# A change to a kernel

A Trainium2 kernel in raw Bass for eight cores. Each change is traced through the code before it is run; then its result is given, and at the end why.

## The inputs

The reference program's inputs, by name, type and shape, before any split over the cores:

~~~text
L0_attn_x: float32 [16, 2048, 1024]
L0_attn_past_kv: float32 [16, 64, 64]
L0_attn_W_qkv: float32 [1024, 3072]
L0_attn_gn_weight: float32 [16]
L0_attn_gn_bias: float32 [16]
L0_ffn_Wq: float32 [1024, 2560]
L0_ffn_Wkv: float32 [1024, 5120]
L0_ffn_Ws: float32 [1024, 40]
L0_ffn_Wd: float32 [1024, 40]
L0_ffn_Wo: float32 [64, 5120]
~~~

## The kernel

This version passes the check below. Parts that the changes do not touch are left out, as marked.

~~~python
import numpy as np
import ml_dtypes
import concourse.bass as bass
import concourse.mybir as mybir
from concourse.alu_op_type import AluOpType as OP
from concourse.bass_utils import run_bass_kernel_spmd
from contextlib import ExitStack
F32 = mybir.dt.float32
BF16 = mybir.dt.bfloat16
AF = mybir.ActivationFunctionType
AX = mybir.AxisListType
NB = 2
T = 2048
C = 1024
NT = 16
NCT = 8
NH = 16
NP = 8
EF = 5
NPF = 4
NPAIR = 8
EPS = 1e-5
MARGIN = 1.01
CHUNKS = (
    ((0, 0, 512),),
    ((0, 512, 640), (1, 0, 384)),
    ((1, 384, 640), (2, 0, 256)),
    ((2, 256, 640), (3, 0, 128)),
    ((3, 128, 640),),
)
SEMS = (
    "c0", "const", "tp", "xe", "pkvz", "pkvd", "pkv", "mbz", "wsd", "whl", "wlow", "dg0", "dg1",
    "idb", "xl0", "xl1", "xl2", "xl3", "bs", "lst", "lnl", "rstd", "nrs", "nmr", "nrm", "th0", "th1", "tl0", "tl1",
    "wB0", "wB1", "pj", "qk", "vv", "qg", "kt", "kd", "st", "sm", "um", "rec", "mb", "ro", "re", "rs", "rst0", "rst1",
    "gnv", "gnr", "gna", "gnw", "rrl", "tm", "xb", "x1", "xst0", "xst1", "xst2", "hic", "lo", "lge", "gc", "gat",
    "wF0", "wF1", "wF2", "gt", "gq", "ac", "su", "qt0", "qt1", "sq", "mx", "nq", "gm", "ga", "gd", "bc", "vo",
    "sg", "ex", "pv", "rl", "oe", "wo", "woz", "zp", "ze", "zq", "zr", "xr0", "xr1", "xr2", "xr3", "xr4", "yv", "yo0", "yo1", "yo2", "yo3",
    "yo4",
)
GROUPS = tuple((kind, w) for kind in range(3) for w in range(4))
LAST = tuple((1, w) for w in range(4)) + ((0, 0),) + tuple((2, w) for w in range(4)) + ((0, 1), (0, 2), (0, 3))
def groups(A):
    return LAST if A == NPAIR - 1 else GROUPS
def heads(A):
    return [r for r, (kind, _) in enumerate(groups(A)) if kind < 2]
def bounds(A):
    return {4: A, 9: A + 1, 10: A + 2, 11: A + 3} if A == NPAIR - 1 else {7: A}
def places(A):
    return 15 if A == NPAIR - 1 else 12
def make_consts():
    c = {}
    c["c_identb"] = np.eye(128, dtype=np.float32).astype(ml_dtypes.bfloat16)
    gamma = 1.0 - 2.0 ** (-5.0 - np.arange(NH, dtype=np.float64))
    s = np.arange(128, dtype=np.float64)
    dm = np.zeros((128, NH, 128), np.float64)
    for h in range(NH):
        diff = s[None, :] - s[:, None]
        dm[:, h, :] = np.where(diff >= 0, np.power(gamma[h], np.maximum(diff, 0.0)), 0.0)
    c["c_dmask"] = dm.reshape(128, NH * 128).astype(np.float32)
    gq = np.zeros((128, NP, 128), np.float64)
    g128 = np.zeros((128, NP), np.float64)
    for p in range(NP):
        for hh in range(2):
            gq[64 * hh:64 * hh + 64, p, :] = np.power(gamma[2 * p + hh], s + 1.0)[None, :]
            g128[64 * hh:64 * hh + 64, p] = gamma[2 * p + hh] ** 128
    c["c_gq"] = gq.reshape(128, NP * 128).astype(np.float32)
    c["c_g128"] = g128.astype(np.float32)
    c["c_kdec"] = np.power(gamma[None, :], 127.0 - s[:, None]).astype(np.float32)
    c["c_mean"] = np.full((128, 128), 1.0 / 128.0, np.float32)
    two = np.zeros((2, 130), np.float32)
    two[:, 0:128] = 1.0
    two[0, 128] = -1.0
    two[1, 129] = -1.0
    c["c_two"] = two
    cc = np.zeros((128, 8), np.float32)
    cc[:, 0] = EPS
    cc[:, 1] = 1e-30
    cc[:, 2] = np.log(0.125 * MARGIN)
    cc[:, 3:8] = np.arange(5)[None, :]
    c["c_cols"] = cc
    return c
def order(b):
    for i in range(NT + 2 if b == 0 else 0):
        yield "masked", 2 * i
        if i >= 2:
            yield "rows", 2 * (i - 2)
        yield "masked", 2 * i + 1
        if i >= 2:
            yield "rows", 2 * (i - 2) + 1
        yield "sums", i - 1
    for i in range(NT - 4 if b else 0):
        yield "masked", 2 * i
        yield "sums", i
        yield "rows", 2 * i
        yield "rows", 2 * i + 1
    if b:
        for i in range(NT - 4, NT + 2):
            yield "masked", 2 * i
            if i - 2 >= NT - 4:
                yield "rows", 2 * (i - 2)
                yield "rows", 2 * (i - 2) + 1
            if i - 1 >= NT - 4:
                yield "sums", i - 1
def run(S):
    def step(name, i):
        next(S[name][i], None)
    def rest(name, i):
        for _ in S[name][i]:
            pass
    for t in range(NT):
        for _ in range(3):
            step("ln1", 0)
        if t >= 4 and t % 4 < 3:
            step("qkv", 0)
    rest("ln1", 0)
    rest("qkv", 0)
    for q in range(2 * NP):
        for i, ch in enumerate("rdrdrddrdrrddrrddrddrd"):
            if ch == "r":
                step("ret", q)
            elif q + 1 < 2 * NP:
                step("qkv", q + 1)
            else:
                step("proj", 0)
            if q < NP:
                if i % 3 == 1:
                    step("ln1", 1)
            elif q == NP and i < 12:
                if i % 3 == 2:
                    step("gn", 0)
            elif i % 3 != 2:
                step("prep", 0)
        rest("ret", q)
        if q + 1 < 2 * NP:
            rest("qkv", q + 1)
        if q == NP - 1:
            rest("ln1", 1)
    rest("gn", 0)
    rest("prep", 0)
    for i in range(48):
        step("proj", 0)
        if i < 8:
            if i % 2 == 1:
                step("gn", 1)
        elif i % 2 == 1:
            step("prep", 1)
    rest("proj", 0)
    for A in range(NPAIR):
        later = A + 1 < NPAIR
        done = 0
        for i in range(60):
            if later and (A + 2 < NPAIR or i % 6 != 5):
                step("proj", A + 1)
            while done < (i + 1) * 66 // 60:
                step("att", A)
                if not later and (done < 14 or done % 2 == 0):
                    step("proj", A)
                if A == NPAIR - 2 and done >= 19 and done % 2 == 1:
                    step("part", 0)
                if A == NPAIR - 1 and done < 18 and done % 2 == 0:
                    step("part", 0)
                if A == NPAIR - 1 and done == 18:
                    rest("part", 0)
                if A == NPAIR - 1 and done >= 19:
                    step("out", 1)
                done += 1
            if A < NPF - 1 and i % 2 == 1:
                step("prep", 1)
            if A == NPF:
                step("out", 0)
                if i % 2:
                    step("out", 0)
        if A + 2 < NPAIR:
            rest("proj", A + 1)
        rest("att", A)
        if A == NPF - 2:
            rest("prep", 1)
        if A == NPF:
            rest("out", 0)
    rest("out", 1)
def build():
    nc = bass.Bass("TRN2", target_bir_lowering=False)
    d = {}
    d["x"] = nc.dram_tensor("x", [NB, T, C], F32, kind="ExternalInput").ap()
    d["Wqkv"] = nc.dram_tensor("Wqkv", [C, 3 * C], F32, kind="ExternalInput").ap()
    d["pkv"] = nc.dram_tensor("pkv", [NP, 128, 64], F32, kind="ExternalInput").ap()
    d["gnw"] = nc.dram_tensor("gnw", [NH], F32, kind="ExternalInput").ap()
    d["gnb"] = nc.dram_tensor("gnb", [NH], F32, kind="ExternalInput").ap()
    d["Wq"] = nc.dram_tensor("Wq", [C, 2560], F32, kind="ExternalInput").ap()
    d["Wkv"] = nc.dram_tensor("Wkv", [C, 5120], F32, kind="ExternalInput").ap()
    d["Wswd"] = nc.dram_tensor("Wswd", [C, 80], F32, kind="ExternalInput").ap()
    d["Wo"] = nc.dram_tensor("Wo", [320, 1024], F32, kind="ExternalInput").ap()
    for k, v in make_consts().items():
        dt = BF16 if v.dtype == ml_dtypes.bfloat16 else F32
        d[k] = nc.dram_tensor(k, list(v.shape), dt, kind="ExternalInput").ap()
    d["y"] = nc.dram_tensor("y", [NB, T, C], F32, kind="ExternalOutput").ap()
    x1d = nc.dram_tensor("x1d", [NB, T, C], F32).ap()
    rd = nc.dram_tensor("rd", [NB, T, C], BF16).ap()
    with ExitStack() as top:
        def sb(st, name, shape, dt):
            return st.enter_context(nc.sbuf_tensor(name, shape, dt))
        identb = sb(top, "identb", [128, 128], BF16)
        g128 = sb(top, "g128", [128, NP], F32)
        kdec = sb(top, "kdec", [128, NH], F32)
        meanm = sb(top, "meanm", [128, 128], F32)
        two = sb(top, "two", [2, 130], F32)
        cols = sb(top, "cols", [128, 8], F32)
        gnwB = sb(top, "gnwB", [128, NH], F32)
        gnbB = sb(top, "gnbB", [128, NH], F32)
        whi = sb(top, "whi", [128, 8 * 80], BF16)
        wlo = sb(top, "wlo", [128, 8 * 80], BF16)
        gates_f = [sb(top, f"gatesf{i}", [128, NT * 80], F32) for i in range(2)]
        wsdf = gates_f[1]
        norm0 = gates_f[1][:, 0:1024]
        mask_b = [sb(top, f"maskb{i}", [128, NT * 80], BF16) for i in range(2)]
        mv = sb(top, "mv", [128, 2 * NT], F32)
        lnv = sb(top, "lnv", [128, NT], F32)
        rstd = sb(top, "rstd", [128, NT], F32)
        nrs = sb(top, "nrs", [128, 2], F32)
        nmr = sb(top, "nmr", [128, 2], F32)
        st12 = sb(top, "st12", [128, 12], F32)
        gnst = sb(top, "gnst", [128, 32 * 6], F32)
        gnc = sb(top, "gnc", [128, 48], F32)
        nm = sb(top, "nm", [2, 16], F32)
        ns = sb(top, "ns", [128, 64], F32)
        nq = sb(top, "nq", [128, 4], BF16)
        bias = sb(top, "bias", [128, 12], F32)
        rl = sb(top, "rl", [128, 8], F32)
        sq = sb(top, "sq", [128, 512], BF16)
        acc = [sb(top, f"acc{i}", [128, 256], F32) for i in range(2)]
        qs = [sb(top, f"qs{i}", [128, 512], BF16) for i in range(2)]
        with ExitStack() as px:
            xn = [sb(px, "xn0", [128, NCT * T], BF16)]
        zpart = sb(top, "zpart", [128, NT * 384], F32)
        xl = [sb(top, f"xl{i}", [128, C], F32) for i in range(2)]
        xn.append(sb(top, "xn1", [128, NCT * T], BF16))
        wF = [sb(top, f"wF{i}", [128, 8 * 640], BF16) for i in range(2)]
        with ExitStack() as p4:
            qT = [sb(p4, "qT0", [128, T], BF16)]
            kT = [sb(p4, "kT0", [128, T], BF16)]
            va = [sb(p4, "va0", [128, 32 * 65], BF16)]
            prod = [sb(p4, f"prod{i}", [128, 1280], BF16) for i in range(3)]
            wF.append(sb(p4, "wF2", [128, 8 * 640], BF16))
            qT.append(sb(p4, "qT1", [128, T], BF16))
            kT.append(sb(p4, "kT1", [128, T], BF16))
            va.append(sb(p4, "va1", [128, 32 * 65], BF16))
            P = [[sb(p4, f"P{i}{j}", [128, 512], BF16) for j in range(2)] for i in range(4)]
            o_all = sb(p4, "oall", [128, NT * 512], BF16)
            with ExitStack() as p3:
                xs = [sb(p3, f"xs{i}", [128, C], F32) for i in range(3)]
                tmp = sb(p3, "tmp", [128, C], F32)
                hi = [sb(p3, f"hi{i}", [128, C], BF16) for i in range(2)]
                lo = sb(p3, "lo", [128, C], BF16)
                xlT = [sb(p3, f"xlT{i}", [128, C], BF16) for i in range(2)]
                rr = sb(p3, "rr", [128, C], BF16)
                ge = [sb(p3, f"ge{i}", [128, 320], F32) for i in range(2)]
                gs = sb(p3, "gs", [128, 320], F32)
            with ExitStack() as p5:
                wo = sb(p5, "wo", [128, 3 * 1024], BF16)
                x1s = [sb(p5, f"x1s{i}", [128, C], F32) for i in range(3)] + xl
                zprod = [sb(p5, f"zp{i}", [128, 8 * 320 + 64], BF16) for i in range(2)]
                zT = [sb(p5, f"zT{i}", [128, 384], BF16) for i in range(2)]
        with ExitStack() as p2:
            qB = [sb(p2, "qB0", [128, T], BF16)]
            kB = [sb(p2, "kB0", [128, T], BF16)]
            vB = [sb(p2, "vB0", [128, T], BF16)]
            wB = [sb(p2, "wB0", [128, 3 * 1024], BF16)]
            dm = [sb(p2, "dm0", [128, 256], F32)]
            gq = [sb(p2, "gq0", [128, 128], F32)]
            wB.append(sb(p2, "wB1", [128, 3 * 1024], BF16))
            kd = sb(p2, "kd", [128, T], BF16)
            sb(p2, "gap", [128, 32], BF16)
            qB.append(sb(p2, "qB1", [128, T], BF16))
            kB.append(sb(p2, "kB1", [128, T], BF16))
            vB.append(sb(p2, "vB1", [128, T], BF16))
            qg = sb(p2, "qg", [128, T], BF16)
            sd = [sb(p2, f"sd{i}", [128, 1024], BF16) for i in range(2)]
            Mf = sb(p2, "Mf", [128, 15 * 64], F32)
            Mb = sb(p2, "Mb", [128, 15 * 128], BF16)
            rst = [sb(p2, f"rst{i}", [128, 512], BF16) for i in range(2)]
            dm.append(sb(p2, "dm1", [128, 256], F32))
            gq.append(sb(p2, "gq1", [128, 128], F32))
            pkvb = sb(p2, "pkvb", [128, NP * 128], BF16)
        PJ = [top.enter_context(nc.psum_tensor(f"PJ{i}", [128, 512], F32)) for i in range(3)]
        RB = top.enter_context(nc.psum_tensor("RB", [128, 512], F32))
        SP_ = [top.enter_context(nc.psum_tensor(f"S{i}", [128, 512], F32)) for i in range(2)]
        SR = [SP_[0], SP_[1], RB, PJ[2]]
        with ExitStack() as ps1:
            TPB = ps1.enter_context(nc.psum_tensor("TPB", [128, 2048], BF16))
        with ExitStack() as ps2:
            UP = [ps2.enter_context(nc.psum_tensor(f"U{i}", [128, 512], F32)) for i in range(2)]
        s = {n: top.enter_context(nc.semaphore("s_" + n)) for n in SEMS}
        NCONST = 6
        def hi_landed(eng, n):
            if n < NT:
                eng.wait_ge(s["tp"], n + 1)
            else:
                eng.wait_ge(s[f"th{n % 2}"], 16 * ((n - NT) // 2 + 1))
        def lo_landed(eng, m):
            eng.wait_ge(s[f"tl{m % 2}"], 16 * (m // 2 + 1))
        def x_landed(eng, n):
            if n < NT:
                eng.wait_ge(s[f"xl{n % 4}"], 16 * (n // 4 + 1))
            else:
                eng.wait_ge(s[f"xl{n % 3}"], 16 * (4 + (n - NT) // 3 + 1))
        def x_buffer(n):
            return (xs + [tmp])[n % 4] if n < NT else xs[n % 3]
        def x1_stored(eng, last):
            for k in range(3):
                count = sum(1 for n in range(32, last + 1) if n % 3 == k)
                if count:
                    eng.wait_ge(s[f"xst{k}"], 16 * count)
        def retention_over(eng):
            eng.wait_ge(s["re"], 64)
            eng.wait_ge(s["rs"], 64)
            eng.wait_ge(s["rst0"], 16 * 32)
            eng.wait_ge(s["rst1"], 16 * 32)
        def pair_free(eng, A):
            if A == 1:
                retention_over(eng)
            elif A >= 2:
                eng.wait_ge(s["pv"], (A - 1) * 64)
        def row_tile(n):
            return d["x"][n // 16 % 2, n % 16 * 128:(n % 16 + 1) * 128, :]
        def blocks(q):
            if q == 0:
                return [(kind, blk) for blk in range(4) for kind in range(3)]
            return [(kind, blk) for kind in range(3) for blk in range(4)]
        def pj_ring(width):
            n = 0
            while True:
                yield n + 1, PJ[n % width[0]]
                n += 1
        def sync_program(sy):
            def load_x(n):
                k = n % 4 if n < NT else n % 3
                sy.dma_start(out=x_buffer(n)[:, :], in_=row_tile(n)).then_inc(s[f"xl{k}"], 16)
            def decay(q):
                p = q % NP
                sy.dma_start(out=dm[q % 2][:, :], in_=d["c_dmask"][:, p * 256:(p + 1) * 256]).then_inc(s[f"dg{q % 2}"], 16)
                sy.dma_start(out=gq[q % 2][:, :], in_=d["c_gq"][:, p * 128:(p + 1) * 128]).then_inc(s[f"dg{q % 2}"], 16)
            def transpose_hi(n):
                b, t = n // 16 % 2, n % 16
                sy.dma_start_transpose(out=xn[b].ap().rearrange("p (a t) -> p a t", a=NCT)[:, :, t * 128:(t + 1) * 128],
                                       in_=hi[n % 2][:, :]).then_inc(s[f"th{n % 2}"], 16)
            def ln1(b):
                for t in range(NT):
                    n = b * 16 + t
                    yield
                    yield
                    sy.wait_ge(s["nrm"], n + 1)
                    if n + 4 < NT:
                        load_x(n + 4)
                    elif n >= 13 and n + 3 < 34:
                        load_x(n + 3)
                    if b:
                        transpose_hi(n)
                    yield
            def qkv(q):
                yield
            def ret(q):
                def store(g):
                    k = q * 4 + g
                    sy.wait_ge(s["re"], k + 1)
                    sy.dma_start(out=rd[q // NP, g * 512:(g + 1) * 512, q % NP * 128:(q % NP + 1) * 128].rearrange(
                        "(c t) j -> t c j", c=4), in_=rst[k % 2].ap().rearrange("p (c j) -> p c j", c=4)).then_inc(
                            s[f"rst{k % 2}"], 16)
# ... lines 368 to 387 left out
            def load_r(m):
                sy.dma_start(out=rr[:, :], in_=rd[m // 16, m % 16 * 128:(m % 16 + 1) * 128, :]).then_inc(s["rrl"], 16)
            def gn(b):
                if b:
                    sy.wait_ge(s["tm"], 16 * b)
                sy.wait_ge(s["rst0"], 16 * 16 * (b + 1))
                sy.wait_ge(s["rst1"], 16 * 16 * (b + 1))
                load_r(b * 16)
                yield
# ... lines 397 to 431 left out
            def proj(A):
                p = A % NPF
                for g in range(places(A)):
                    for c in range(5):
# ... lines 436 to 446 left out
            def att(A):
                yield
            def part():
                yield
            def out(b):
                def store_y(t):
                    sy.wait_ge(s["yv"], (b * 16 + t + 1) * 2)
                    m = b * 16 + t
                    sy.dma_start(out=d["y"][b, t * 128:(t + 1) * 128, :], in_=x1s[m % 5][:, :]).then_inc(
                        s[f"yo{m % 5}"], 16)
                x1_stored(sy, 63)
                sy.wait_ge(s["lo"], 32)
                def load(m):
                    if m >= 5:
                        sy.wait_ge(s[f"yo{m % 5}"], 16 * (m // 5))
                    sy.dma_start(out=x1s[m % 5][:, :], in_=x1d[m // 16, m % 16 * 128:(m % 16 + 1) * 128, :]).then_inc(
                        s[f"xr{m % 5}"], 16)
# ... lines 464 to 466 left out
                for what, i in order(b):
                    if what == "rows" and i % 2 == 1:
                        t = i // 2
                        store_y(t)
# ... lines 471 to 483 left out
            run({"ln1": [ln1(b) for b in range(NB)], "qkv": [qkv(q) for q in range(2 * NP)],
                 "ret": [ret(q) for q in range(2 * NP)], "gn": [gn(b) for b in range(NB)],
                 "prep": [prep(b) for b in range(NB)], "proj": [proj(A) for A in range(NPAIR)],
                 "att": [att(A) for A in range(NPAIR)], "part": [part()],
                 "out": [out(b) for b in range(NB)]})
            for k in range(5):
                sy.wait_ge(s[f"yo{k}"], 16 * ((2 * NT - k + 4) // 5))
        def gpsimd_program(g):
            def weights_b(q):
                p = q % NP
                for kind in range(3):
                    g.dma_start(out=wB[q % 2][:, kind * 1024:(kind + 1) * 1024].rearrange("p (a j) -> p a j", a=8),
                                in_=d["Wqkv"].rearrange("(a p) j -> p a j", p=128)[
                                    :, :, kind * C + p * 128:kind * C + (p + 1) * 128]).then_inc(s[f"wB{q % 2}"], 16)
            def weights_f(i):
                p, kind = i // 3 % NPF, i % 3
                w = d["Wq"] if kind == 0 else d["Wkv"]
                c0 = p * 640 + (2560 if kind == 2 else 0)
                g.dma_start(out=wF[kind].ap().rearrange("p (a j) -> p a j", a=8),
                            in_=w.rearrange("(a p) j -> p a j", p=128)[:, :, c0:c0 + 640]).then_inc(s[f"wF{kind}"], 16)
            def ln1(b):
                yield
            def qkv(q):
                if q + 1 < 2 * NP:
                    if q:
                        g.wait_ge(s["vv"], q * 4)
                    else:
                        g.wait_ge(s["nrm"], 8)
                    weights_b(q + 1)
                yield
# ... lines 514 to 529 left out
            def gn(b):
                yield
            def prep(b):
                def x_plus_bias(m):
                    n = 32 + m
                    x_landed(g, n)
                    x3 = xs[n % 3].ap().rearrange("p (h j) -> p h j", h=NH)
                    g.tensor_tensor(out=x3, in0=x3, in1=gnc[:, 32:48].unsqueeze(2).to_broadcast([128, NH, 64]),
                                    op=OP.add).then_inc(s["xb"], 1)
                def products(m):
                    g.wait_ge(s["rrl"], 16 * (m + 1))
                    if m:
                        g.wait_ge(s["x1"], m)
                    if b:
                        g.wait_ge(s["lo"], m)
                    g.tensor_tensor(out=tmp.ap().rearrange("p (h j) -> p h j", h=NH),
                                    in0=rr.ap().rearrange("p (h j) -> p h j", h=NH),
                                    in1=gnc[:, 16:32].unsqueeze(2).to_broadcast([128, NH, 64]),
                                    op=OP.mult).then_inc(s["tm"], 1)
                def low_half(m):
                    g.wait_ge(s["nrm"], 32 + m + 1)
                    if m:
                        lo_landed(g, m - 1)
                    g.tensor_tensor(out=lo[:, :], in0=(tmp[:, :] if b else norm0), in1=hi[m % 2][:, :],
                                    op=OP.subtract).then_inc(s["lo"], 1)
# ... lines 555 to 574 left out
            def proj(A):
                p = A % NPF
                def expert_sum(c):
                    gc = A * 24 + c
# ... lines 579 to 601 left out
                    g.tensor_tensor(out=dst, in0=a4, in1=pr[:, :, :, 4], op=OP.add).then_inc(s["su"], 1)
                if A == NPF:
                    x1_stored(g, 63)
                    g.wait_ge(s["lo"], 32)
# ... lines 606 to 609 left out
                for r in range(12):
                    i = A * 3 + r // 4
                    for c in range(5):
                        if r % 4 == 0 and c == 0 and i + 2 < 3 * NPAIR:
                            if i:
                                g.wait_ge(s["gt"], 32 * i)
# ... lines 616 to 628 left out
            def att(A):
                yield
            def part():
                yield
            def out(b):
                yield
# ... lines 635 to 642 left out
            run({"ln1": [ln1(b) for b in range(NB)], "qkv": [qkv(q) for q in range(2 * NP)],
                 "ret": [ret(q) for q in range(2 * NP)], "gn": [gn(b) for b in range(NB)],
                 "prep": [prep(b) for b in range(NB)], "proj": [proj(A) for A in range(NPAIR)],
                 "att": [att(A) for A in range(NPAIR)], "part": [part()],
                 "out": [out(b) for b in range(NB)]})
        def tensor_program(te):
# ... lines 649 to 652 left out
            def bank(signal, reads=1):
                k = n_pj[0] % width[0]
                if holder[k] is not None:
                    te.wait_ge(s[holder[k][0]], holder[k][1])
                n_pj[0] += 1
                filled[signal] = filled.get(signal, 0) + reads
                holder[k] = (signal, filled[signal])
                return PJ[k]
# ... lines 661 to 704 left out
                def scores(g):
                    if q * 4 + g:
                        te.wait_ge(s["sm"], (q * 4 + g) * 2)
                    for c in range(4):
                        t0 = (g * 4 + c) * 128
                        for hh in range(2):
                            mm = te.matmul(SP_[hh][:, c * 128:(c + 1) * 128], kb[hh * 64:hh * 64 + 64, t0:t0 + 128],
                                           qb[hh * 64:hh * 64 + 64, t0:t0 + 128], start=True, stop=True)
                    mm.then_inc(s["st"], 1)
# ... lines 714 to 767 left out
            def gn(b):
                yield
                te.wait_ge(s["gnv"], b * 5 + 3)
                te.matmul(bank("gnr")[:, 0:2], meanm[:, :], gnc[:, 0:2], start=True, stop=True).then_inc(s["pj"], 1)
                yield
# ... lines 773 to 792 left out
            def proj(A):
                b = A // NPF
                def chunk(r, c):
                    kind, w = groups(A)[r]
# ... lines 797 to 824 left out
            def att(A):
                p = A % NPF
                qt, kt_, v_ = qT[p % 2], kT[p % 2], va[p % 2]
                last = A == NPAIR - 1
                te.wait_ge(s["qt0"], 64 * A + (48 if last else 64))
                te.wait_ge(s["qt1"], 64 * A + (32 if last else 64))
# ... lines 831 to 877 left out
            def out(b):
                te.wait_ge(s["wo"], 48)
                te.wait_ge(s["woz"], 1)
                for what, i in order(b):
                    if what == "rows":
                        t, half = i // 2, i % 2
                        if half == 0:
# ... lines 885 to 902 left out
            run({"ln1": [ln1(b) for b in range(NB)], "qkv": [qkv(q) for q in range(2 * NP)],
                 "ret": [ret(q) for q in range(2 * NP)], "gn": [gn(b) for b in range(NB)],
                 "prep": [prep(b) for b in range(NB)], "proj": [proj(A) for A in range(NPAIR)],
                 "att": [att(A) for A in range(NPAIR)], "part": [part()],
                 "out": [out(b) for b in range(NB)]})
        def vector_program(v):
# ... lines 909 to 911 left out
            def own():
                n_gc[0] += 1
                v.wait_ge(s["gc"], n_gc[0])
            def stats(n, t):
                x_ = x_buffer(n)
                if n:
                    v.wait_ge(s["lst"], n)
                for half in range(2):
                    ins = v.bn_stats(out=st12[:, half * 6:(half + 1) * 6], in_=x_[:, half * 512:(half + 1) * 512])
                ins.then_inc(s["bs"], 1)
                v.wait_ge(s["bs"], n + 1)
                v.bn_aggr(out=mv[:, 2 * t:2 * t + 2], in_=st12[:, :]).then_inc(s["lst"], 1)
# ... lines 924 to 939 left out
            def qkv(q):
                for kind, blk in blocks(q):
                    next(ring)
                    yield
            def ret(q):
                p = q % NP
                def scores(g):
                    v.wait_ge(s["st"], q * 4 + g + 1)
                    if q * 4 + g >= 2:
                        v.wait_ge(s["ro"], q * 4 + g - 1)
                    for hh in range(2):
                        v.tensor_tensor(out=sd[g % 2][:, hh * 512:(hh + 1) * 512].rearrange("p (c t) -> p c t", c=4),
                                        in0=SP_[hh].ap().rearrange("p (c t) -> p c t", c=4),
                                        in1=dm[q % 2][:, hh * 128:(hh + 1) * 128].unsqueeze(1).to_broadcast([128, 4, 128]),
                                        op=OP.mult).then_inc(s["sm"], 1)
                def out_stats(g):
                    v.wait_ge(s["re"], q * 4 + g + 1)
                    v.bn_stats(out=gnst[:, (p * 4 + g) * 6:(p * 4 + g + 1) * 6], in_=rst[g % 2][:, :]).then_inc(s["rs"], 1)
# ... lines 958 to 1031 left out
                def part(buf, lo_, dl):
                    return buf.rearrange("p (g e) -> p g e", e=EF)[:, :, lo_:lo_ + EF - dl]
# ... lines 1034 to 1096 left out
            def proj(A):
                b, p = A // NPF, A % NPF
                pair_free(v, A)
                if A == 0:
                    v.wait_ge(s["ro"], 60)
                v.memset(va[p % 2].ap().rearrange("p (g j) -> p g j", j=65)[:, :, 64:65], 1.0).then_inc(s["vo"], 1)
                for r in range(places(A)):
# ... lines 1104 to 1106 left out
                    for c in range(5):
# ... lines 1108 to 1134 left out
                        if c == 0 and r - 3 in bounds(A):
                            q_ = bounds(A)[r - 3]
                            v.wait_ge(s["ga"], 2 * q_ + 2)
                            if q_ >= NPAIR:
                                v.wait_ge(s["bc"], q_)
                            v.tensor_scalar(out=nm[:, 14:16], in0=two[:, 128:130], scalar1=nm[:, 12:13], scalar2=None,
# ... lines 1141 to 1143 left out
                        if c == 4 and r - 1 in heads(A):
# ... lines 1145 to 1150 left out
                            if r - 1 in bounds(A):
                                q_ = bounds(A)[r - 1]
                                v.wait_ge(s["mx"], z + 1)
                                if q_:
                                    v.wait_ge(s["gq"], q_)
                                if A < NPAIR - 1:
                                    v.tensor_reduce(out=nq.ap().rearrange("p (k h) -> p k h", k=2),
                                                    in_=ns.ap().rearrange("p (k t h) -> p k h t", k=2, h=2),
# ... lines 1159 to 1166 left out
            def att(A):
                p = A % NPF
                width[0] = 2
                for e in range(66):
# ... lines 1171 to 1185 left out
            def part():
                for i in range(NT + 1):
                    if i < NT:
                        v.wait_ge(s["oe"], (NPAIR - 2 + 1) * 8 - 8 + (i // 4 + 1) * 2)
                        for half in range(2):
                            z4 = zprod[i % 2][:, half * 960:(half + 1) * 960].rearrange("p (h e j) -> p h e j", h=3, e=EF)
# ... lines 1192 to 1203 left out
            def out(b):
# ... lines 1205 to 1215 left out
                for what, i in order(b):
# ... lines 1217 to 1225 left out
                    if what == "masked" and i < 2 * NT and not b:
# ... lines 1227 to 1232 left out
                        v.tensor_tensor(out=z4, in0=o3.unsqueeze(2).to_broadcast([128, 4, EF, 64]),
                                        in1=m3.unsqueeze(3).to_broadcast([128, 4, EF, 64]),
                                        op=OP.mult).then_inc(s["zp"], 1)
                    if what == "rows":
                        t, half = i // 2, i % 2
                        m = b * 16 + t
# ... lines 1239 to 1256 left out
            run({"ln1": [ln1(b) for b in range(NB)], "qkv": [qkv(q) for q in range(2 * NP)],
                 "ret": [ret(q) for q in range(2 * NP)], "gn": [gn(b) for b in range(NB)],
                 "prep": [prep(b) for b in range(NB)], "proj": [proj(A) for A in range(NPAIR)],
                 "att": [att(A) for A in range(NPAIR)], "part": [part()],
                 "out": [out(b) for b in range(NB)]})
        def scalar_program(sc):
            width = [3]
            ring = pj_ring(width)
            def inverse_std(n, t):
                sc.wait_ge(s["lst"], n + 1)
                sc.activation(out=lnv[:, t:t + 1], in_=mv[:, 2 * t + 1:2 * t + 2], func=AF.Ln, bias=cols[:, 0:1],
                              scale=1.0).then_inc(s["lnl"], 1)
                sc.wait_ge(s["lnl"], n + 1)
                sc.activation(out=rstd[:, t:t + 1], in_=lnv[:, t:t + 1], func=AF.Exp, scale=-0.5).then_inc(s["rstd"], 1)
# ... lines 1271 to 1283 left out
            def qkv(q):
                for kind, blk in blocks(q):
                    n, ps = next(ring)
                    sc.wait_ge(s["pj"], n)
                    sc.copy(out=(qB, kB, vB)[kind][q % 2][:, blk * 512:(blk + 1) * 512],
                            in_=ps[:, :]).then_inc(s["vv" if kind == 2 else "qk"], 1)
                    yield
            def ret(q):
                def evict(g):
                    k = q * 4 + g
                    sc.wait_ge(s["ro"], k + 1)
                    if k >= 2:
                        sc.wait_ge(s["rs"], k - 1)
                        sc.wait_ge(s[f"rst{k % 2}"], 16 * (k // 2))
                    sc.copy(out=rst[k % 2][:, :], in_=RB[:, :]).then_inc(s["re"], 1)
# ... lines 1299 to 1332 left out
            def gn(b):
                yield
                next(ring)
                yield
                sc.wait_ge(s["gnv"], b * 5 + 4)
                sc.activation(out=gnc[:, 7:8], in_=gnc[:, 6:7], func=AF.Ln, bias=cols[:, 0:1],
                              scale=-1.0).then_inc(s["gna"], 1)
                sc.wait_ge(s["gna"], b * 2 + 1)
                sc.activation(out=gnc[:, 8:9], in_=gnc[:, 7:8], func=AF.Exp, scale=-0.5).then_inc(s["gna"], 1)
                yield
# ... lines 1343 to 1380 left out
            def proj(A):
                p = A % NPF
                for r in range(places(A)):
                    for c in range(5):
# ... lines 1385 to 1402 left out
                        if c == 2 and r - 3 in bounds(A):
                            q_ = bounds(A)[r - 3]
                            n, ps = next(ring)
                            sc.wait_ge(s["pj"], n)
                            b0 = 2 * (p % 2) if A < NPAIR - 1 else 4 + 2 * (q_ - A)
                            sc.copy(out=bias[:, b0:b0 + 2], in_=ps[:, 0:2]).then_inc(s["bc"], 1)
                        yield
            def att(A):
                p = A % NPF
                sc.wait_ge(s["bc"], A + 1)
                if A == 0:
                    retention_over(sc)
                width[0] = 2
                for e in range(66):
                    for f in ((e, e + 1) if e % 2 == 0 and e < 64 else ()):
                        k = A * 64 + f
                        b0 = 2 * (p % 2) if A < NPAIR - 1 else 4 + 2 * (f // 16)
                        if A == NPAIR - 1 and f % 16 == 0:
                            sc.wait_ge(s["bc"], A + f // 16 + 1)
                        for hh in range(2):
# ... lines 1423 to 1429 left out
            def part():
                for i in range(NT + 1):
                    yield
                    if i:
                        next(ring)
                    yield
            def out(b):
                for what, i in order(b):
                    if what == "rows" or what == "sums" and 0 <= i < NT:
                        next(ring)
                    yield
            sc.preload_act_table_set("natural_log_exp_and_others")
            sc.wait_ge(s["c0"], 16)
            run({"ln1": [ln1(b) for b in range(NB)], "qkv": [qkv(q) for q in range(2 * NP)],
                 "ret": [ret(q) for q in range(2 * NP)], "gn": [gn(b) for b in range(NB)],
                 "prep": [prep(b) for b in range(NB)], "proj": [proj(A) for A in range(NPAIR)],
                 "att": [att(A) for A in range(NPAIR)], "part": [part()],
                 "out": [out(b) for b in range(NB)]})
        with nc.Block() as block:
# ... lines 1449 to 1480 left out
~~~

## The check

Each version is built for the chip and then run in the instruction-level simulator with its race detector on. The run must end, and the outputs must be finite and agree with the reference within bounds. A version can fail by a data race, a semaphore race, a deadlock, NaN or inf, wrong values, a read of memory that it has not written, or a refusal by the build. The simulator fills memory that was never written with NaN and refuses most reads of bytes that still belong to an earlier tile.

## Change 1, to the kernel above

~~~diff
--- before.py
+++ after.py
@@ -82,11 +82,9 @@
 def order(b):
     for i in range(NT + 2 if b == 0 else 0):
         yield "masked", 2 * i
-        if i >= 2:
-            yield "rows", 2 * (i - 2)
+        yield ("rows", 2 * (i - 2)) if i >= 2 else ("none", 0)
         yield "masked", 2 * i + 1
-        if i >= 2:
-            yield "rows", 2 * (i - 2) + 1
+        yield ("rows", 2 * (i - 2) + 1) if i >= 2 else ("none", 0)
         yield "sums", i - 1
     for i in range(NT - 4 if b else 0):
         yield "masked", 2 * i
@@ -161,8 +159,10 @@
                     step("part", 0)
                 if A == NPAIR - 1 and done == 18:
                     rest("part", 0)
-                if A == NPAIR - 1 and done >= 19:
-                    step("out", 1)
+                if A % NPF == NPF - 1 and done >= 19:
+                    step("out", A // NPF)
+                    if A < NPF and (done - 19) % 4 == 3:
+                        step("out", 0)
                 done += 1
             if A < NPF - 1 and i % 2 == 1:
                 step("prep", 1)
~~~

### Trace

1. The diff has two hunks.
 - `order(0)`: the first two trips gain `("none", 0)` items where nothing was yielded. This touches only the item list that every engine's `out` iterates.
 - `run`: `step("out", 1)` at `A == 7, done >= 19` becomes `step("out", A // NPF)` at A = 3 and A = 7, with an extra `step("out", 0)` every fourth `done` at A = 3. It touches the issue order of `out(0)` on all engines, and through it `o_all`, `zprod`, `zT`, `x1s`, `wo`, the PJ ring, and `oe`, `zp`, `xr*`, `yo*`.

2. Item count. `order(0)` has 18 trips. Each now yields five items, 90 in all. At A = 3, k = done − 19 runs 0..46. That gives 47 steps plus 11 extras (k = 3, 7, ..., 43), so 58 items. At A = 4 there are 60 + 30 = 90 steps for the 32 left, and an exhausted generator returns None through `next(..., None)`. A = 7 has `A < NPF` false, so `out(1)` advances exactly as before.

3. Does "none" shift the ring on one engine? Scalar tests `what == "rows" or what == "sums" and 0 <= i < NT`; "none" skips `next(ring)` and still yields. Sync tests `what == "rows" and i % 2 == 1`. Vector prints explicit `"masked"` and `"rows"` tests, tensor a `"rows"` test. The rest of their bodies is left out. Every printed branch ignores "none".

4. Is attention output ready when `masked` asks for it? Item 5i is `masked 2i`, issued at k = 4i, done = 19 + 4i: tile 0 at 19, tile 4 at 35, tile 8 at 51; tile 12 would be 67 and falls into A = 4. Attention block f // 16 covers four tiles, so block 0 ends at f = 15, block 1 at f = 31, block 2 at f = 47. Scores are issued in pairs at even e. This is the same spacing as `out(1)` at A = 7, whose `masked 2i` also lands on done = 19 + 4i for i < 12. `part` shows the `oe` granularity: 8 per pair, 2 per four tiles.

5. Could `out(0)` wait on all 32 `oe` counts? That would stall vector before its own later `att(3)` steps. Its `oe` wait is among the lines left out; no printed line sets such a value. The question stays open as a risk.

6. Buffer overlays. `wo`, the first three `x1s`, `zprod` and `zT` reuse the space of `xs`, `tmp`, `hi`, `lo`, `xlT`, `rr`, `ge`. `rest("prep", 1)` runs at A = 2, before any new `out(0)` step. Gpsimd `proj(4)` begins at A = 3, i = 0, with `x1_stored(g, 63)` and `lo >= 32`. Sync `out` repeats both waits before loading. Tensor waits `wo >= 48` and `woz >= 1`. The `wo` fill itself is left out, in or beside the A == NPF branch already issued by then.

7. `x1s[3]` and `x1s[4]` are `xl`, and `zpart` (24576 bytes) plus `xl` (8192) cover exactly the 32768 bytes of `xn0`. Can a load overwrite `xn0` while `proj(3)` reads it? `proj(3)` is finished in issue order at A = 2. At done = 19, i = 18, so 19 steps of `proj(4)` have gone, to r = 3, c = 3. The Trainium skill states that matmuls complete in program order, so any sync wait on a `proj(4)` result covers all `proj(3)` matmuls. Sync's exact waits are left out; four rows of progress make such a wait likely.

8. Ring and PSUM. `width[0] = 2` has held since `att(0)`, and `SR[3]` is `PJ[2]`, so scores stay off the two ring banks. `bank` waits on the holder, and its counts come from issue order, as do the evictors' rings. Interleaving `proj(4)` with `out(0)` changes all of them together.

9. Does `att(4)` overwrite `o_all` early? `masked` reads now come sooner than before, which widens that distance. Tile 12 is item 60, reached at A = 4 after three more steps, well before block 3 of pair 4. `part` begins using `zprod` at A = 6, after `rest("out", 0)` at A = 4.

10. Weighing: the riskiest new access is vector's `masked` read of `o_all` during `att(3)`; the issue order places each tile after its block, as at A = 7. The secondary risk is the `xl` load over `xn0`, ordered through `proj(4)`. A whole-pair `oe` wait for batch 0 would deadlock, but nothing printed shows one. The forecast is a pass.

Verdict before the run: it passes the check (chance of passing: 68 in 100).

### Result

The version passed the check. It also gave the right result on a Trainium2 chip.

## Why change 1 passed

A near version deadlocked:

~~~text
DeadlockException: Deadlock detected!
simulate(): machine quiescent with 5 timeline(s) still parked — deadlock:
  Core 0: DVE waits for an instruction of its own.
  Core 0: DVE is stuck at I-27721 (EventSemaphore, just before kernel.py:1235): s_oe (Sem184) is 26 and must be >= 28. DVE I-27730 (TensorTensor, kernel.py:1183) would add 1, but comes 9 instructions after this wait, on the same engine; 37 more instructions would add to it.
[cut]
~~~

From that version to this one:

~~~diff
--- before.py
+++ after.py
@@ -83,9 +83,7 @@
     for i in range(NT + 2 if b == 0 else 0):
         yield "masked", 2 * i
-        if i >= 2:
-            yield "rows", 2 * (i - 2)
+        yield ("rows", 2 * (i - 2)) if i >= 2 else ("none", 0)
         yield "masked", 2 * i + 1
-        if i >= 2:
-            yield "rows", 2 * (i - 2) + 1
+        yield ("rows", 2 * (i - 2) + 1) if i >= 2 else ("none", 0)
         yield "sums", i - 1
     for i in range(NT - 4 if b else 0):
~~~

The riskiest place is vector's `masked` read of `o_all` during pair 3, because the same vector queue must first issue the instructions that raise `oe`. The near version has the same steps in `run`, but its first two trips of `order(0)` yield three items each, so `masked 2i` is item 5i − 4 for i of at least 2. With one extra step in four, that is done = 16 + 4i: tile 4 at 32.

The message fits. Pair 3 starts at `oe` = 24, and the step of two per four tiles, as in `part`, makes tile 4 need 24 + 4 = 28. The count stood at 26, block 0 only, and the instruction that adds to it came "9 instructions after this wait, on the same engine". The wait's own line is left out, but the message places it "just before kernel.py:1235", which is the product under `if what == "masked"`; tile 4 is the first tile that needs 28.

The line `yield ("rows", 2 * (i - 2)) if i >= 2 else ("none", 0)` and its twin give every trip five items. Five items take four `done` values, so `masked 2i` falls at done = 19 + 4i: tile 4 at 35, tile 8 at 51, tile 12 after `rest("att", 3)`. That is the spacing `order(1)` already has at A = 7.

The deciding rule comes from the message: a wait cannot be met by a later instruction of its own queue.

The trace in hindsight. Step 4 decided it: "the same spacing as `out(1)` at A = 7", built on the five items per trip of step 2. Recounted, 47 + 11 = 58 steps, 32 items left, and tiles at 19, 35 and 51 all hold.

Step 1's "every engine's `out`" is not shown for gpsimd, whose printed `out` is a bare `yield`.

Step 5's doubt is settled: the near version's wait is for 28, a block count, not 32. Step 7 called sync's covering wait "likely" over left-out lines, and step 6 guessed where `wo` is filled; the pass shows that neither broke this version, without showing which line protects it. The trace did not say that the `none` items themselves put the waits for tiles 4 and 8 three steps later.

To carry over. When work is moved earlier into an interleaved issue order, number its items and place each wait against the same queue's own producing step, the short first trips included, since they shift every later item.
